# A change to a kernel

A Trainium2 kernel in raw Bass. Each change is traced through the code before it is run; then its result is given, and at the end why.

## The kernel

This version passes the check below. Parts that the changes do not touch are left out, as marked.

~~~python
import concourse.bass as bass
from concourse import mybir
from contextlib import ExitStack
import numpy as np
def sandwich_kernel(nc, x, w_in, offsets, amplitudes, sharpness, ln1_w, ln1_b, w_qkv, w_proj,
                    ln2_w, ln2_b, gate_w, gate_b, w1, w2, out):
    fp32, bf16 = mybir.dt.float32, mybir.dt.bfloat16
    ALU, ACT, AX = mybir.AluOpType, mybir.ActivationFunctionType, mybir.AxisListType
    B, L, D = x.shape
    P = 128
    T = B * L
    TT = T // P
    H = offsets.shape[0]
    NK = offsets.shape[1]
    DH = D // H
    SCALE = float(np.float32(1.0) / np.sqrt(np.float32(DH)))
    EPS = 1e-5
    E, _, HID = w1.shape
    HC = HID // P
    U = B * H
    QB = L // P
    N = 512
    G = T // N
    TG = N // P
    LEAST = -3.0e38
    PAIRS = H // 2
    RUNS = [(0, 3, 0), (3, 2, 1), (5, 1, 2)]
    KR = 6 * DH
    QK_DMAS = 2 * len(RUNS)
    REL = 2 * L - 1
    TAW = 2 * L - P
    VM = 32
    NS = -(-((T - E) // P + E) // 4) * 4
    tokens_dram = nc.dram_tensor("tokens", (T, D), fp32, kind="Internal").ap()
    moe_dram = nc.dram_tensor("moe_out", (T + NS * P, D), fp32, kind="Internal").ap()
    parts_dram = [nc.dram_tensor(f"parts{a}", (2, 3, D, T), bf16, kind="Internal").ap() for a in range(2)]
    maxima_dram = nc.dram_tensor("maxima_rows", (2, 3 * QB, P), bf16, kind="Internal").ap()
    bias_dram = nc.dram_tensor("bias_rows", (H, 2 * L), fp32, kind="Internal").ap()
    with ExitStack() as ctx:
        def sb(name, shape, dt=fp32):
            return ctx.enter_context(nc.sbuf_tensor(name, shape, dt))
        def sem(name):
            return ctx.enter_context(nc.semaphore(name))
# ... lines 44 to 47 left out
        v_nat = sb("v_nat", [P, TT, D])
        q_rows = sb("q_rows", [P, 2, T], bf16)
        k_rows = sb("k_rows", [P, 2, T], bf16)
        tables = sb("tables", [P, 4096])
        bias_tab = tables[:, 0:2 * TAW].rearrange("p (s c) -> p s c", s=2)
        qb_rows = tables[:, 0:T].bitcast(bf16).rearrange("p (s n) -> p s n", s=2)
        kb_rows = tables[:, T:2 * T].bitcast(bf16).rearrange("p (s n) -> p s n", s=2)
        NT = 4
        logit = sb("logit", [P, NT, L])
        prob_mem = sb("prob_mem", [P, 2 * QB * L])
        prob = prob_mem[:, :].rearrange("p (s k q) -> p s k q", s=2, k=QB)
        bias_e = prob_mem[:, 0:4096].rearrange("p (t n) -> p t n", t=2)
        rel_pos = prob_mem[:, 4096:6144]
        bias_row = prob_mem[:, 6144:6144 + N]
        parts = prob_mem[:, 8192:14336].bitcast(bf16).rearrange("p (s t n) -> p s t n", s=2, t=3)
        rest = prob_mem[:, 14336:16384].rearrange("p (r s n) -> p r s n", r=2, s=2)
        WE = 2 * HID
        at = [0]
        def inside(n):
            at[0] += n
            return prob_mem[:, at[0] - n:at[0]]
        slot_rows = inside(4 * D).rearrange("p (r d) -> p r d", r=4)
        slot_feat = inside(4 * P).rearrange("p (r n) -> p r n", r=4)
        hidden = inside(2 * HID).rearrange("p (r c n) -> p r c n", r=2, c=HC)
        w_ring = inside(4 * WE).rearrange("p (r w) -> p r w", r=4)
        y_ring = inside(4 * D).rearrange("p (r d) -> p r d", r=4)
        has_place = inside(TT * P // 2).bitcast(bf16).rearrange("p (t n) -> p t n", t=TT)
        assert at[0] <= 2 * QB * L
        v_ring = sb("v_ring", [P, 2, TT, VM])
        o_ring = sb("o_ring", [P, 2, L // 4])
        w_in_nat = sb("w_in_nat", [P, 3, D])
        w_in_t = sb("w_in_t", [P, 3, D])
        w_qkv_sb = sb("w_qkv_sb", [P, 3, D])
        w_proj_sb = sb("w_proj_sb", [P, D])
        gate_w_sb = sb("gate_w_sb", [P, E])
        gate_b_sb = sb("gate_b_sb", [P, E])
        w_moe = sb("w_moe", [P, E, 2 * HID])
        ln_par = sb("ln_par", [P, 4])
        bias_par = sb("bias_par", [P, 3, 2])
        neg_sharp = sb("neg_sharp", [P, 2])
        amp_sel = sb("amp_sel", [P, 2, VM])
        ident = sb("ident", [P, P])
        ident_b = sb("ident_b", [P, P], bf16)
        eps_col = sb("eps_col", [P, 1])
        order = sb("order", [P, E])
        stats = sb("stats", [P, TT, 6])
        meanvar = sb("meanvar", [P, TT, 2])
# ... lines 95 to 106 left out
        before = sb("before", [P, P], bf16)
# ... lines 108 to 134 left out
        bank = ctx.enter_context(nc.psum_tensor("bank", [P, 8, N], fp32))
        SA = [bank[:, 0:2, :], bank[:, 2:4, :]]
        SB = [bank[:, 4, :], bank[:, 5, :]]
        AV = [bank[:, 6, :], bank[:, 7, :]]
        def spread_ap(ap, *dims):
            return bass.AP(ap.tensor, ap.offset, [list(ap.ap[0])] + [list(d) for d in dims])
        x_loaded = [sem(f"x_loaded{g}") for g in range(G)]
        bias_loaded = sem("bias_loaded")
# ... lines 143 to 197 left out
        proj_mm = sem("proj_mm")
        proj_added = sem("proj_added")
        x_added = sem("x_added")
        gate_mm = sem("gate_mm")
        gate_step = sem("gate_step")
        moe_consts_ready = sem("moe_consts_ready")
        tokens_stored = sem("tokens_stored")
        rank_mm = sem("rank_mm")
        numbers_ready = sem("numbers_ready")
        numbers_mm = sem("numbers_mm")
        gather_known = sem("gather_known")
        expert_known = sem("expert_known")
        slots_loaded = [sem(f"slots_loaded{n}") for n in range(4)]
        slot_t_mm = sem("slot_t_mm")
        slot_t_ready = sem("slot_t_ready")
        tokens_known = sem("tokens_known")
        w_ready = sem("w_ready")
        up_mm = sem("up_mm")
        gelu_done = sem("gelu_done")
        down_mm = sem("down_mm")
        y_ready = sem("y_ready")
        y_scattered = [sem(f"y_scattered{n}") for n in range(4)]
        y_loaded = [sem(f"y_loaded{g}") for g in range(G)]
        y_added = sem("y_added")
        out_ready = sem("out_ready")
        out_stored = sem("out_stored")
        past_wait_dve = sem("past_wait_dve")
        past_wait_pool = sem("past_wait_pool")
        SHIFT_BY = "ADADADAD"
        shift_sem = {"D": shift_dve, "A": shift_act}
        def shift_count(i, l):
            who = SHIFT_BY[l % QB]
            per_body = 4 * SHIFT_BY.count(who)
            return i * per_body + sum(SHIFT_BY[m % QB] == who for m in range(l + 1))
        ACT_TILES = (2, 2, 2, 2, 1, 2)
        def act_tiles_before(n):
            return G * sum(ACT_TILES[:n])
        def dve_tiles_before(n):
            return n * TT - act_tiles_before(n)
        def norm_group_out(eng, n, g):
            eng.wait_ge(ln_out_dve, dve_tiles_before(n) + (g + 1) * (TG - ACT_TILES[n]))
            eng.wait_ge(ln_out_act, act_tiles_before(n) + (g + 1) * ACT_TILES[n])
        def use_of_block(u, qb):
            return u * (QB + 1) - 1 + (qb if qb < 3 else qb + 1)
        def use_of_maxima(u):
            return (u + 1) * (QB + 1) + 2
        LAST_MAXIMA = use_of_block(U, 0)
        AU = 2
# ... lines 246 to 248 left out
        def _(sp):
# ... lines 250 to 258 left out
            sp.dma_start(gate_w_sb[:], gate_w).then_inc(weights_loaded, 16)
            sp.dma_start(gate_b_sb[:], bass.AP(gate_b.tensor, gate_b.offset, [[0, P], [1, E]])).then_inc(weights_loaded, 16)
            for n, v in enumerate((ln1_w, ln1_b, ln2_w, ln2_b)):
                sp.dma_start(ln_par[:, n:n + 1], v.rearrange("(d o) -> d o", o=1)).then_inc(weights_loaded, 16)
            def store_bias():
                sp.wait_ge(bias_out, 1)
                for c in range(4):
                    sp.dma_start(bias_dram[:, c * N:(c + 1) * N], bias_row[VM * c:VM * c + H, :]).then_inc(bias_stored, 16)
            def store_parts(a, groups):
                for g in groups:
                    for s in range(2):
                        sp.wait_ge(part_lo[a], 2 * g + s + 1)
                        sp.dma_start(parts_dram[a][s, :, :, g * N:(g + 1) * N].rearrange("t p n -> p t n"),
                                     parts[:, s, :, g * N:(g + 1) * N]).then_inc(parts_stored[a], 16)
                    if a == 0 and g == 0:
                        store_bias()
                sp.wait_ge(parts_stored[a], 16 * 2 * (groups[-1] + 1))
            def rows_of(a, h, slot, q_dst, k_dst, loaded, tokens=slice(0, T)):
                for row, n, k_part in RUNS:
                    at = slice(row * DH, (row + n) * DH)
                    sp.dma_start(q_dst[at, slot, tokens],
                                 parts_dram[a][0, 0:n, bass.ds(h * DH, DH), tokens]).then_inc(loaded, 16)
                    k_src = parts_dram[a][1, k_part, bass.ds(h * DH, DH), tokens]
                    sp.dma_start(k_dst[at, slot, tokens],
                                 bass.AP(k_src.tensor, k_src.offset, [[0, n], [T, DH], [1, tokens.stop - tokens.start]])
                                 ).then_inc(loaded, 16)
            def first_rows(a):
                store_parts(a, range(G // 2))
                rows_of(a, 0, 0, q_rows, k_rows, first_loaded[a], slice(0, L))
                if a == 0:
                    sp.wait_ge(bias_stored, 16 * 4)
                    table_of(0, 0)
                store_parts(a, range(G // 2, G))
                rows_of(a, 0, 0, q_rows, k_rows, qk_loaded[a][0], slice(L, T))
            def table_of(h, slot):
                row = bias_dram[bass.ds(h, 1), 0:TAW]
                src = bass.AP(row.tensor, row.offset, [[1, P], [1, TAW]])
                sp.dma_start(bias_tab[:, slot, :], src).then_inc(tab_loaded[slot], 16)
            sp.wait_ge(ones_ready, 1)
# ... lines 298 to 304 left out
            def pair1(i):
                for hl in range(2):
                    h = 2 * i + hl
                    if True:
                        sp.wait_ge(sa_done[0], QB * B * (h + 1))
                        rows_of(0, h + 2, hl, q_rows, k_rows, qk_loaded[0][hl])
                        sp.wait_ge(max_done[0], QB * B * (h + 1))
                        table_of(h + 2, hl)
            pair1(0)
            with sp.Fori(1, PAIRS - 1) as i:
                pair1(i)
            first_rows(1)
            rows_of(1, 1, 1, q_rows, k_rows, qk_loaded[1][1])
            sp.wait_ge(kb_minus, 4)
            for h in range(2):
                rows_of(1, h, h, qb_rows, kb_rows, qkb_loaded[h])
            def maxima_of(u, slot, use, count_first=False):
                sp.wait_ge(max_done[1], use + 1)
                head_slot, b = (slot // B) % 2, slot % B
                sp.dma_start(maxima_dram[slot % 2], max_rows[:, slot % 2, :]).then_inc(mrow_stored, 16)
                sp.wait_ge(mrow_stored, 16 * (u + 1))
                sp.dma_start(qb_rows[KR:KR + 3, head_slot, b * L:(b + 1) * L],
                             maxima_dram[slot % 2].rearrange("(p q) c -> p (q c)", p=3)).then_inc(mrow_loaded[slot % 2], 16)
            maxima_of(0, 0, use_of_maxima(0))
            def pair2(i, first=False, last=False):
                for ul in range(4):
                    u = 4 * i + ul
                    if not (last and ul == 3):
                        use = LAST_MAXIMA if last and ul == 2 else use_of_maxima(u + 1)
                        maxima_of(u + 1, (ul + 1) % 4, use)
                    if ul % 2 == 0:
                        hb = 2 * i + ul // 2 + 1
                        slot = (ul // 2 + 1) % 2
                        if not (first and ul == 0):
                            sp.wait_ge(sb_done[1], 2 * QB * u)
                            if not (last and ul == 2):
                                rows_of(1, hb, slot, qb_rows, kb_rows, qkb_loaded[slot])
                        if not last:
                            sp.wait_ge(sa_done[1], use_of_block(u + AU - 1, QB - 1) + 1)
                            rows_of(1, hb + 1, 1 - slot, q_rows, k_rows, qk_loaded[1][1 - slot])
            pair2(0, first=True)
            with sp.Fori(1, PAIRS - 1) as i:
                pair2(i)
            pair2(PAIRS - 1, last=True)
            token_tiles = tokens_dram.rearrange("(t p) d -> p t d", p=P)
            for g in range(G):
                norm_group_out(sp, 4, g)
                sp.dma_start(token_tiles[:, g * TG:(g + 1) * TG, :], norm[:, g * TG:(g + 1) * TG, :]).then_inc(tokens_stored, 16)
            for n in range(4):
                sp.wait_ge(y_scattered[n], 16 * (NS // 4))
            moe_tiles = moe_dram[0:T].rearrange("(t p) d -> p t d", p=P)
            for g in range(G):
                sp.dma_start(norm[:, g * TG:(g + 1) * TG, :], moe_tiles[:, g * TG:(g + 1) * TG, :]).then_inc(y_loaded[g], 16)
            out_tiles = out.rearrange("b (t p) d -> p (b t) d", p=P)
            for g in range(G):
                sp.wait_ge(out_ready, g + 1)
                sp.dma_start(out_tiles[:, g * TG:(g + 1) * TG, :], norm[:, g * TG:(g + 1) * TG, :]).then_inc(out_stored, 16)
            sp.wait_ge(out_stored, 16 * G)
        @block.gpsimd
        def _(pool):
            steps = [0]
            def chain(ins):
                steps[0] += 1
                ins.then_inc(pool_step, 1)
                pool.wait_ge(pool_step, steps[0])
            nc.gpsimd.iota(rel_pos, [[-1, 2 * L]], base=L - 1, channel_multiplier=0,
                           allow_small_or_imprecise_dtypes=True).then_inc(consts_ready, 1)
            chain(nc.gpsimd.memset(ident[:], 0.0))
            chain(nc.gpsimd.affine_select(out=ident[:], in_=ident[:], compare_op=ALU.not_equal, fill=1.0, base=0,
                                          pattern=[[-1, P]], channel_multiplier=1))
            nc.gpsimd.tensor_copy(ident_b[:], ident[:]).then_inc(ident_ready, 1)
            nc.gpsimd.memset(eps_col[:], EPS).then_inc(ident_ready, 1)
            chain(nc.gpsimd.memset(amp_sel[:], 1.0))
            chain(nc.gpsimd.affine_select(out=amp_sel[:], in_=amp_sel[:], compare_op=ALU.is_ge, fill=0.0, base=0,
                                          pattern=[[P, 2], [-NK, VM]], channel_multiplier=1))
            nc.gpsimd.affine_select(out=amp_sel[:], in_=amp_sel[:], compare_op=ALU.is_ge, fill=0.0,
                                    base=NK - 1, pattern=[[-P, 2], [NK, VM]], channel_multiplier=-1).then_inc(mask_ready, 1)
            pool.wait_ge(ident_ready, 2)
            pool.wait_ge(mask_ready, 1)
            for rows in (q_rows, k_rows):
                chain(nc.gpsimd.memset(rows[32:64], 0.0))
                chain(nc.gpsimd.memset(rows[64:P], 0.0))
            chain(nc.gpsimd.memset(v_ring[:], 0.0))
            chain(nc.gpsimd.memset(v_ring[:, :, :, DH:DH + 1], 1.0))
            pool.sem_inc(ones_ready, 1)
            nc.gpsimd.iota(order[:], [[-1, E]], base=E, channel_multiplier=0,
                           allow_small_or_imprecise_dtypes=True).then_inc(consts_ready, 1)
            pool.wait_ge(consts_ready, 2)
            chain(nc.gpsimd.memset(onehot[:], 0.0))
            chain(nc.gpsimd.memset(ones_b[:], 1.0))
# ... lines 395 to 399 left out
            for dst, pattern, base, per_row in ((tile_start, [[P, NS + 1]], 0, 0), (tile_no, [[1, NS]], 0, 0),
                                                (next_tile_no, [[1, TT]], 1, 0), (row_no, [[0, 1]], 0, 1),
                                                (col_no, [[1, P]], 0, 0), (spare_no, [[P, NS]], P + T, 1)):
                chain(nc.gpsimd.iota(dst[:], pattern, base=base, channel_multiplier=per_row,
                                     allow_small_or_imprecise_dtypes=True))
            pool.sem_inc(moe_consts_ready, 1)
            def v_of(a, h, slot, wait):
                if wait:
                    pool.wait_ge(av_done[a], B * (h - 1))
                pool.sem_inc(past_wait_pool, 1)
                nc.gpsimd.tensor_copy(v_ring[:, slot, :, 0:DH],
                                      v_nat[:, :, bass.ds(h * DH, DH)]).then_inc(v_ready[a], 1)
            pool.wait_ge(v_evac[0], G)
            def pair1(i, first=False):
                for hl in range(2):
                    v_of(0, 2 * i + hl, hl, not first)
            pair1(0, first=True)
            with pool.Fori(1, PAIRS) as i:
                pair1(i)
            pool.wait_ge(max_done[0], QB * U)
            pool.wait_ge(v_ready[0], H)
            nc.gpsimd.memset(kb_rows[32:64], -1.0).then_inc(kb_minus, 1)
            pool.wait_ge(kb_minus, 1)
            nc.gpsimd.memset(kb_rows[64:P], 0.0).then_inc(kb_minus, 1)
            nc.gpsimd.memset(qb_rows[64:P], 0.0).then_inc(kb_minus, 1)
            pool.wait_ge(kb_minus, 3)
            nc.gpsimd.memset(qb_rows[32:64], 0.0).then_inc(kb_minus, 1)
            pool.wait_ge(kb_minus, 4)
            def split_maxima(u, slot):
                pool.wait_ge(max_done[1], use_of_block(u, QB - 1) + 1 if not isinstance(u, int) or u else QB)
                m, r = unit_max[:, slot, :], max_rest[:, slot]
                hi, mid, lo = (max_parts[:, slot, n * QB:(n + 1) * QB] for n in range(3))
                pool.sem_inc(past_wait_pool, 1)
                nc.gpsimd.tensor_copy(hi, m).then_inc(split_step, 1)
                pool.wait_ge(split_step, 4 * u + 1)
                nc.gpsimd.tensor_tensor(r[:, 0, :], m, hi, ALU.subtract).then_inc(split_step, 1)
                pool.wait_ge(split_step, 4 * u + 2)
                pool.sem_inc(past_wait_pool, 1)
                nc.gpsimd.tensor_copy(mid, r[:, 0, :]).then_inc(split_step, 1)
                pool.wait_ge(split_step, 4 * u + 3)
                nc.gpsimd.tensor_tensor(lo, r[:, 0, :], mid, ALU.subtract).then_inc(split_step, 1)
            pool.wait_ge(v_evac[1], G)
            pool.wait_ge(av_done[0], U)
            split_maxima(0, 0)
            split_maxima(1, 1)
            def pair2(i, first=False, last=False):
                for ul in range(4):
                    if ul % 2 == 0:
                        v_of(1, 2 * i + ul // 2, ul // 2, not first)
                    if not (last and ul >= 2):
                        split_maxima(4 * i + ul + AU, ul % 2)
            pair2(0, first=True)
            with pool.Fori(1, PAIRS - 1) as i:
                pair2(i)
            pair2(PAIRS - 1, last=True)
            pool.wait_ge(tokens_stored, 16 * G)
            def gather(j):
                nc.gpsimd.indirect_dma_start(out=slot_rows[:, j % 4, :], out_offset=None, in_=tokens_dram,
                                             in_offset=bass.IndirectOffsetOnAxis(ap=gather_u[:, j:j + 1], axis=0)
                                             ).then_inc(slots_loaded[j % 4], 16)
            pool.wait_ge(gather_known, 1)
            for j in range(4):
                gather(j)
            pool.wait_ge(tokens_known, 1)
            for j in range(NS):
                if j + 4 < NS:
                    pool.wait_ge(slot_t_mm, j + 1)
                    gather(j + 4)
                pool.wait_ge(y_ready, j + 1)
                nc.gpsimd.indirect_dma_start(out=moe_dram, out_offset=bass.IndirectOffsetOnAxis(ap=token_u[:, j:j + 1], axis=0),
                                             in_=y_ring[:, j % 4, :], in_offset=None).then_inc(y_scattered[j % 4], 16)
        @block.scalar
        def _(act):
            def norm_part(n, src, dst):
                act.wait_ge(ln_aggr, (n + 1) * TT)
                nc.scalar.activation(std[:], meanvar[:, :, 1], ACT.Sqrt, bias=eps_col[:, 0:1]).then_inc(ln_std, 1)
                act.wait_ge(ln_shift, n + 1)
                for g in range(G):
                    for t in range((g + 1) * TG - ACT_TILES[n], (g + 1) * TG):
                        nc.scalar.activation(dst[:, t, :], src[:, t, :], ACT.Identity, scale=rstd[:, t:t + 1],
                                             bias=shift_by[:, t:t + 1]).then_inc(ln_out_act, 1)
            def feature_major(a, par):
                for g in range(G):
                    act.wait_ge(tp_done, a * G + g + 1)
                    dst, src = feat[:, g * N:(g + 1) * N], bank[:, g, :]
                    if par is None:
                        nc.scalar.copy(dst, src).then_inc(feat_ready, 1)
                    else:
                        nc.scalar.activation(dst, src, ACT.Identity, scale=ln_par[:, par:par + 1],
                                             bias=ln_par[:, par + 1:par + 2]).then_inc(feat_ready, 1)
            def projections(a):
                for g in range(G):
# ... lines 492 to 516 left out
            def evacuate(a, u, slot, wait):
                act.wait_ge(av_done[a], u + 1)
                if wait:
                    act.wait_ge(unit_t_mm[a], u - 1)
                nc.scalar.copy(o_ring[:, slot, :], AV[slot][:, 0:L // 4]).then_inc(o_ready[a], 1)
            projections(0)
            def shift(i, l):
                if SHIFT_BY[l % QB] == "A":
                    act.wait_ge(max_done[0], 4 * QB * i + l + 1)
                    t = logit[:, l % NT, :]
                    nc.scalar.activation(t, t, ACT.Identity, scale=-1.0,
                                         bias=row_max[:, l % QB:l % QB + 1]).then_inc(shift_act, 1)
            def pair1(i, first=False, last=False):
                for l in range(4 * QB):
                    ul, qb = l // QB, l % QB
# ... lines 532 to 553 left out
            projections(1)
            def pair2(i, first=False, last=False):
                for ul in range(4):
                    u = 4 * i + ul
                    if not (first and ul < 2):
                        act.wait_ge(av_done[1], u - 1)
                    for kb in range(QB):
                        if kb == 3 and not (first and ul < 1):
                            evacuate(1, u - 1, (ul - 1) % 2, not (first and ul < 3))
                        for half in range(2):
                            act.wait_ge(sb_done[1], 8 * QB * i + 2 * (QB * ul + kb) + half + 1)
                            nc.scalar.activation(prob[:, ul % 2, kb, half * N:(half + 1) * N], SB[half],
                                                 ACT.Exp).then_inc(exp_done[1], 1)
# ... lines 567 to 572 left out
            feature_major(3, 2)
            def four_tiles(i, first=False):
                for n in range(4):
                    j = 4 * i + n
                    act.wait_ge(up_mm, j + 1)
                    if not (first and n < 2):
                        act.wait_ge(down_mm, j - 1)
                    nc.scalar.activation(hidden[:, n % 2, :, :], bank[:, 2 + n % 2, :].rearrange("p (c n) -> p c n", c=HC),
                                         ACT.Gelu_apprx_tanh).then_inc(gelu_done, 1)
# ... lines 582 to 586 left out
        def _(dve):
            dve.wait_ge(bias_loaded, 48)
            nc.vector.tensor_scalar(neg_sharp[:], bias_par[:, 2, :], -1.0, None, ALU.mult).then_inc(sharp_ready, 1)
            dve.wait_ge(sharp_ready, 1)
            nc.vector.tensor_tensor(neg_sharp[:], neg_sharp[:], bias_par[:, 2, :], ALU.min).then_inc(sharp_ready, 1)
            def norm_stats(n, src, before=None):
                for t in range(TT):
                    if before and t % TG == 0:
                        before(t // TG)
                    nc.vector.bn_stats(stats[:, t, :], src[:, t, :]).then_inc(ln_stats, 1)
                for t in range(TT):
                    dve.wait_ge(ln_stats, n * TT + t + 1)
                    nc.vector.bn_aggr(meanvar[:, t, :], stats[:, t, :]).then_inc(ln_aggr, 1)
            def norm_apply(n, src, dst, then=None):
                dve.wait_ge(ln_std, n + 1)
                nc.vector.reciprocal(rstd[:], std[:]).then_inc(ln_rstd, 1)
# ... lines 603 to 618 left out
            ins.then_inc(amp_ready, 1)
            def feature_major(a, par=None):
                for g in range(G):
                    dve.wait_ge(tp_done, a * G + g + 1)
                    dst, src = feat[:, g * N:(g + 1) * N], bank[:, g, :]
                    if par is None:
                        nc.vector.tensor_copy(dst, src).then_inc(feat_ready, 1)
                    else:
                        nc.vector.tensor_scalar(dst, src, ln_par[:, par:par + 1], ln_par[:, par + 1:par + 2],
                                                ALU.mult, ALU.add).then_inc(feat_ready, 1)
# ... lines 629 to 646 left out
            def scale_unit(a, u, h, b, slot):
                out_t = AV[slot][:, L // 4:L // 2].rearrange("p (s c m) -> p c s m", s=2, c=4)
                dve.wait_ge(unit_t_mm[a], u + 1)
                dve.sem_inc(past_wait_dve, 1)
                nc.vector.reciprocal(recip[:, slot], out_t[:, :, :, DH]).then_inc(unit_recip[a], 1)
                dve.wait_ge(unit_recip[a], u + 1)
                dve.sem_inc(past_wait_dve, 1)
                nc.vector.tensor_tensor(norm[:, b * QB:(b + 1) * QB, bass.ds(h * DH, DH)].rearrange("p (c s) j -> p c s j", s=2),
                                        out_t[:, :, :, 0:DH], spread_ap(recip[:, slot], [2, 4], [1, 2], [0, DH]),
                                        ALU.mult).then_inc(unit_scaled[a], 1)
            def shift(i, l):
                if SHIFT_BY[l % QB] == "D":
                    dve.wait_ge(max_done[0], 4 * QB * i + l + 1)
                    t = logit[:, l % NT, :]
                    nc.vector.tensor_scalar(t, t, row_max[:, l % QB:l % QB + 1], None, ALU.subtract).then_inc(shift_dve, 1)
            def pair1(i, first=False):
                for l in range(4 * QB):
                    s, qb = 4 * QB * i + l, l % QB
# ... lines 665 to 668 left out
                    if not (first and l < NT):
                        dve.wait_ge(sb_done[0], 2 * (s - NT) + 2)
                    dve.sem_inc(past_wait_dve, 1)
                    tab = bias_tab[:, head_slot, qb * P + L - 1:qb * P + L]
                    bias = bass.AP(tab.tensor, tab.offset, [list(tab.ap[0]), [-1, L]])
# ... lines 674 to 691 left out
            def add_x(g, ts):
                nc.vector.tensor_tensor(x_res[:, ts, :], x_res[:, ts, :], norm[:, ts, :], ALU.add).then_inc(x_added, 1)
# ... lines 694 to 701 left out
            def block_max(u, qb, use, slot):
                dve.wait_ge(sa_done[1], use + 1)
                nc.vector.tensor_reduce(unit_max[:, slot, qb:qb + 1], SA[use_parity[0]].rearrange("p a n -> p (a n)"),
                                        AX.X, ALU.max).then_inc(max_done[1], 1)
            use_parity = [0]
            def maxima_out(use, parity, slot, stored):
                dve.wait_ge(sa_done[1], use + 1)
                if stored is not None:
                    dve.wait_ge(mrow_stored, 16 * stored)
                nc.vector.tensor_copy(max_rows[:, slot, :],
                                      SA[parity][0:3 * QB, 0, 0:P // 2].bitcast(bf16)).then_inc(max_done[1], 1)
# ... lines 713 to 715 left out
            for qb in range(QB):
                use_parity[0] = use_of_block(1, qb) % 2
                block_max(1, qb, use_of_block(1, qb), 1)
                if qb == 2:
                    maxima_out(use_of_maxima(0), use_of_maxima(0) % 2, 0, None)
            def pair2(i, first=False, last=False):
                for ul in range(4):
                    u, lu = 4 * i + ul, ul + AU
                    done = last and ul >= 2
                    for qb in range(QB):
                        if not done:
                            use_parity[0] = use_of_block(lu, qb) % 2
                            block_max(u + AU, qb, use_of_block(u + AU, qb), ul % 2)
                        if qb == 2 and not (last and ul == 3):
                            use = LAST_MAXIMA if done else use_of_maxima(u + 1)
                            parity = (LAST_MAXIMA if done else use_of_maxima(lu - 1)) % 2
                            maxima_out(use, parity, (ul + 1) % 2, None if first and ul == 0 else u)
                    if not (first and ul == 0):
                        scale_unit(1, u - 1, 2 * i + (ul - 1) // 2, (ul - 1) % 2, (ul - 1) % 2)
# ... lines 735 to 739 left out
            def add_projection(g):
                ts = slice(g * TG, (g + 1) * TG)
                dve.wait_ge(proj_mm, g + 1)
                nc.vector.tensor_tensor(y_res[:, ts, :], y_res[:, ts, :],
                                        bank[:, 4 + g, :].rearrange("p (t d) -> p t d", t=TG), ALU.add).then_inc(proj_added, 1)
                dve.wait_ge(proj_added, g + 1)
# ... lines 746 to 748 left out
            def chain(ins):
                n[0] += 1
                ins.then_inc(gate_step, 1)
                dve.wait_ge(gate_step, n[0])
# ... lines 753 to 783 left out
            chain(nc.vector.tensor_tensor(in_tile[:], at_least[:, :, 0:NS], at_least[:, :, 1:NS + 1], ALU.subtract))
            nc.vector.tensor_scalar(numbers[:, :, 0, :], in_tile[:], row_no[:, 0:1], None, ALU.mult).then_inc(numbers_ready, 1)
            nc.vector.tensor_tensor(numbers[:, :, 1, :], in_tile[:], spread_ap(next_tile_no[:, :], [1, TT], [0, NS]),
                                    ALU.mult).then_inc(numbers_ready, 1)
            dve.wait_ge(numbers_mm, 1)
            chain(nc.vector.tensor_copy(slot_token[:], bank[:, 7, 0:NS]))
            chain(nc.vector.scalar_tensor_tensor(slot_token[:], bank[:, 7, NS:2 * NS], float(P), slot_token[:], ALU.mult, ALU.add))
            nc.vector.tensor_scalar(gather_u[:], slot_token[:], -float(P), 0.0, ALU.add, ALU.max).then_inc(gather_known, 1)
            chain(nc.vector.scalar_tensor_tensor(unused[:], slot_token[:], 0.0, spare_no[:], ALU.is_le, ALU.mult))
            nc.vector.scalar_tensor_tensor(token_u[:], slot_token[:], -float(P), unused[:], ALU.add, ALU.add).then_inc(tokens_known, 1)
            chain(nc.vector.tensor_tensor(end_tile[:], first_tile[:], tiles_of[:], ALU.add))
            chain(nc.vector.tensor_tensor(ended[:], spread_ap(end_tile[:, :, :], [0, NS], [1, E]),
                                          spread_ap(tile_no[:, :], [1, NS], [0, E]), ALU.is_le))
            chain(nc.vector.tensor_reduce(expert_f[:], ended[:], AX.X, ALU.add))
            chain(nc.vector.tensor_scalar(expert_f[:], expert_f[:], float(E - 1), None, ALU.min))
            nc.vector.tensor_copy(expert_u[:], expert_f[:]).then_inc(expert_known, 1)
            dve.wait_ge(expert_known, 1)
            dve.wait_ge(moe_loaded, 16 * (1 + E))
            def weights(i, n, first):
                j = 4 * i + n
                e = dve.value_load(expert_u[0:1, bass.ds(j, 1)], min_val=0, max_val=E - 1)
                if not first:
                    dve.wait_ge(down_mm, j - 3)
                    dve.sem_inc(past_wait_dve, 1)
                nc.vector.tensor_copy(w_ring[:, n, :], w_moe[:, bass.ds(e, 1), :].rearrange("p o w -> p (o w)")).then_inc(w_ready, 1)
            def result(i, n, first):
                j = 4 * i + n
                dve.wait_ge(down_mm, j + 1)
                if not first:
                    dve.wait_ge(y_scattered[n], 16 * i)
                    dve.sem_inc(past_wait_dve, 1)
                nc.vector.tensor_copy(y_ring[:, n, :], bank[:, 4 + n % 2, 0:D]).then_inc(y_ready, 1)
            def features(i, n):
                j = 4 * i + n
                dve.wait_ge(slot_t_mm, j + 1)
                if not (isinstance(j, int) and j < 4):
                    dve.wait_ge(up_mm, j - 3)
                dve.sem_inc(past_wait_dve, 1)
                nc.vector.tensor_scalar(slot_feat[:, n, :], bank[:, n % 2, 0:P], ln_par[:, 2:3], ln_par[:, 3:4],
                                        ALU.mult, ALU.add).then_inc(slot_t_ready, 1)
            def four_tiles(i, first=False, last=False):
                for n in range(4):
                    if not (last and n == 3):
                        features(i + (n + 1) // 4, (n + 1) % 4)
                    if not (last and n >= 2):
                        weights(i + (n + 2) // 4, (n + 2) % 4, first and n < 2)
                    if n:
                        result(i, n - 1, first)
                    elif not first:
                        result(i - 1, 3, isinstance(i, int) and i == 1)
            for n in range(2):
                weights(0, n, True)
            features(0, 0)
            four_tiles(0, first=True)
            four_tiles(1)
            with dve.Fori(2, NS // 4 - 1) as i:
                four_tiles(i)
            four_tiles(NS // 4 - 1, last=True)
            result(NS // 4 - 1, 3, False)
            def add_experts(g):
                ts = slice(g * TG, (g + 1) * TG)
                dve.wait_ge(y_loaded[g], 16)
                nc.vector.tensor_tensor(y_res[:, ts, :], y_res[:, ts, :], norm[:, ts, :], ALU.add).then_inc(y_added, 1)
                dve.wait_ge(y_added, g + 1)
            norm_stats(5, y_res, add_experts)
            def add_out(g, ts):
                nc.vector.tensor_tensor(norm[:, ts, :], x_res[:, ts, :], norm[:, ts, :], ALU.add).then_inc(out_ready, 1)
            norm_apply(5, y_res, norm, add_out)
        @block.tensor
        def _(pe):
            pe.wait_ge(ident_ready, 1)
            pe.wait_ge(w_in_loaded, 16)
            for c in range(3):
                ins = nc.tensor.transpose(bank[:, 4, c * D:(c + 1) * D], w_in_nat[:, c, :], ident[:])
            ins.then_inc(w_t_mm, 1)
            def transposes(a, src, wait):
                for g in range(G):
                    wait(g)
                    for tt in range(TG):
                        ins = nc.tensor.transpose(bank[:, g, tt * P:(tt + 1) * P], src[:, g * TG + tt, :], ident[:])
                    ins.then_inc(tp_done, 1)
            def bias_rows():
                pe.wait_ge(feat_ready, G)
                pe.wait_ge(amp_ready, 1)
                pe.wait_ge(bias_exp, 2)
                for t in range(2):
                    for c in range(4):
                        ins = nc.tensor.matmul(bank[VM * c:VM * (c + 1), 3, :], amp_sel[:, t, :],
                                               bias_e[:, t, c * N:(c + 1) * N],
                                               start=(t == 0), stop=(t == 1), tile_position=(0, VM * c))
                ins.then_inc(bias_mm, 1)
            def projections(a, wq, wk, wv):
                for g in range(G):
                    cols = slice(g * N, (g + 1) * N)
                    pe.wait_ge(feat_ready, a * G + g + 1)
                    if g >= 2:
                        pe.wait_ge(part_rest[a], 2 * g - 3)
                    nc.tensor.matmul(bank[:, 4 + 2 * (g % 2), :], wq, feat[:, cols], start=True, stop=True).then_inc(q_mm[a], 1)
                    if g >= 2:
                        pe.wait_ge(part_rest[a], 2 * g - 2)
                    nc.tensor.matmul(bank[:, 5 + 2 * (g % 2), :], wk, feat[:, cols], start=True, stop=True).then_inc(k_mm[a], 1)
                    if a == 0 and g == G - 1:
                        pe.wait_ge(bias_out, 1)
                    for tt in range(TG):
                        t = g * TG + tt
                        ins = nc.tensor.matmul(bank[:, g, tt * P:(tt + 1) * P], feat[:, t * P:(t + 1) * P], wv,
                                               start=True, stop=True)
                    ins.then_inc(v_mm[a], 1)
# ... lines 892 to 896 left out
            def to_natural(a, u, slot, wait):
                pe.wait_ge(o_ready[a], u + 1)
                if wait:
                    pe.wait_ge(unit_scaled[a], u - 1)
                for half in range(2):
                    ins = nc.tensor.transpose(AV[slot][:, L // 4 + half * P:L // 4 + (half + 1) * P],
                                              o_ring[:, slot, half * P:(half + 1) * P], ident[:])
                ins.then_inc(unit_t_mm[a], 1)
            def scores_a(slot, head_slot, b, qb, sem_done):
                lhs = q_rows[:, head_slot, b * L + qb * P:b * L + (qb + 1) * P]
                for j in range(2):
                    ins = nc.tensor.matmul(SA[slot][:, j, :], lhs,
                                           k_rows[:, head_slot, b * L + j * N:b * L + (j + 1) * N], start=True, stop=True)
                ins.then_inc(sem_done, 1)
            def weigh_v(a, ul, kb, last_inc):
                head_slot, b = (ul // B) % 2, ul % B
                W = L // 4
                for c in range(4):
                    ins = nc.tensor.matmul(AV[ul % 2][VM * c:VM * (c + 1), 0:W], v_ring[:, head_slot, b * QB + kb, :],
                                           prob[:, ul % 2, kb, c * W:(c + 1) * W], start=(kb == 0), stop=(kb == QB - 1),
                                           tile_position=(0, VM * c))
                if last_inc:
                    ins.then_inc(av_done[a], 1)
            def before_av(a, i, ul, guard_bank):
                u = 4 * i + ul
                if ul % 2 == 0:
                    pe.wait_ge(v_ready[a], 2 * i + ul // 2 + 1)
                if guard_bank:
                    pe.wait_ge(unit_scaled[a], u - 1)
            pe.wait_ge(part_rest[0], 2 * G)
            pe.wait_ge(v_evac[0], G)
            def block_a(i, l, first):
                s = 4 * QB * i + l
                ul, qb = l // QB, l % QB
                if first and l == 0:
                    pe.wait_ge(first_loaded[0], 16 * QK_DMAS)
                elif l % (2 * QB) == (QB if first and l < 2 * QB else 0):
                    pe.wait_ge(qk_loaded[0][(ul // B) % 2], 16 * QK_DMAS * (i + 1 + l // (4 * QB)))
                if not (first and l < 2):
                    pe.wait_ge(max_done[0], s - 1)
                scores_a(l % 2, (ul // B) % 2, ul % B, qb, sa_done[0])
            def pair1(i, first=False, last=False):
                for l in range(4 * QB):
                    ul, qb = l // QB, l % QB
# ... lines 941 to 974 left out
            pe.wait_ge(v_evac[1], G)
            def block_a2(lu, qb, use, guard, loads=None):
                if loads is not None:
                    pe.wait_ge(qk_loaded[1][(lu // B) % 2], 16 * QK_DMAS * loads)
                if guard:
                    pe.wait_ge(max_done[1], use - 1)
                parity = (qb if lu == 0 else use_of_block(lu, qb)) % 2
                scores_a(parity, (lu // B) % 2, lu % B, qb, sa_done[1])
            def maxima_t(u, use, parity, slot):
                pe.wait_ge(split_step, 4 * u + 4)
                pe.wait_ge(max_done[1], use - 1)
                nc.tensor.transpose(SA[parity][0:3 * QB, 0, 0:P // 2].bitcast(bf16), max_parts[:, slot, :],
                                    ident_b[:]).then_inc(sa_done[1], 1)
# ... lines 988 to 992 left out
            for qb in range(QB):
                block_a2(1, qb, use_of_block(1, qb), True)
                if qb == 2:
                    maxima_t(0, use_of_maxima(0), use_of_maxima(0) % 2, 0)
            def pair2(i, first=False, last=False):
                for ul in range(4):
                    u, lu = 4 * i + ul, ul + AU
                    head_slot, b = ul // B, ul % B
                    done = last and ul >= 2
                    if b == 0:
                        pe.wait_ge(qkb_loaded[head_slot], 16 * QK_DMAS * (i + 1))
                    pe.wait_ge(mrow_loaded[ul % 2], 16 * (2 * i + ul // 2 + 1))
                    for kb in range(QB):
                        lhs = kb_rows[:, head_slot, b * L + kb * P:b * L + (kb + 1) * P]
                        for half in range(2):
                            if not (first and ul == 0 and kb == 0):
                                pe.wait_ge(exp_done[1], 8 * QB * i + 2 * (QB * ul + kb) + half - 1)
                            nc.tensor.matmul(SB[half], lhs, qb_rows[:, head_slot, b * L + half * N:b * L + (half + 1) * N],
                                             start=True, stop=True).then_inc(sb_done[1], 1)
                        if not done:
                            block_a2(lu, kb, use_of_block(u + AU, kb), True,
                                     i + 1 + lu // 4 if kb == 0 and lu % 2 == 0 else None)
                        if kb == 2 and not (last and ul == 3):
                            maxima_t(u + 1, LAST_MAXIMA if done else use_of_maxima(u + 1),
                                     (LAST_MAXIMA if done else use_of_maxima(lu - 1)) % 2, (ul + 1) % 2)
                        if kb < 2:
                            if not (first and ul == 0):
                                pe.wait_ge(exp_done[1], 2 * (8 * (4 * i + ul - 1) + kb + 6) + 2)
                                weigh_v(1, (ul - 1) % 4, kb + 6, kb == 1)
                        else:
                            if kb == 2:
                                before_av(1, i, ul, not (first and ul < 2))
                            pe.wait_ge(exp_done[1], 2 * (8 * (4 * i + ul) + kb - 2) + 2)
                            weigh_v(1, ul, kb - 2, False)
                        if kb == 6 and not (first and ul == 0):
                            to_natural(1, u - 1, (ul - 1) % 2, not (first and ul < 3))
            pair2(0, first=True)
            with pe.Fori(1, PAIRS - 1) as i:
                pair2(i)
            pair2(PAIRS - 1, last=True)
# ... lines 1033 to 1037 left out
            for g in range(G):
                pe.wait_ge(feat_ready, 2 * G + g + 1)
                for tt in range(TG):
                    t = g * TG + tt
                    ins = nc.tensor.matmul(bank[:, 4 + g, tt * P:(tt + 1) * P], feat[:, t * P:(t + 1) * P], w_proj_sb[:],
                                           start=True, stop=True)
                ins.then_inc(proj_mm, 1)
            transposes(3, norm, lambda g: norm_group_out(pe, 4, g))
            pe.wait_ge(proj_added, G)
            for t in range(TT):
                pe.wait_ge(feat_ready, 3 * G + t // TG + 1)
                ins = nc.tensor.matmul(bank[:, 7, t * E:(t + 1) * E], feat[:, t * P:(t + 1) * P], gate_w_sb[:], start=True, stop=True)
            ins.then_inc(gate_mm, 1)
            pe.wait_ge(gate_step, 6)
            out_tiles_e = bank[:, 6, 0:(TT + 1) * E]
            nc.tensor.matmul(out_tiles_e, before[:], onehot[:].rearrange("p t e -> p (t e)"), start=True, stop=False)
            for t in range(TT):
                ins = nc.tensor.matmul(out_tiles_e[:, (t + 1) * E:], ones_b[:], spread_ap(onehot[:, t, :], [0, TT - t], [1, E]),
                                       start=False, stop=(t == TT - 1))
            ins.then_inc(rank_mm, 1)
            pe.wait_ge(numbers_ready, 3)
            for t in range(TT):
                ins = nc.tensor.matmul(bank[:, 7, 0:2 * NS], has_place[:, t, :], numbers[:, t].rearrange("p a j -> p (a j)"),
                                       start=(t == 0), stop=(t == TT - 1))
            ins.then_inc(numbers_mm, 1)
            pe.wait_ge(feat_ready, 4 * G)
            def sorted_rows(i, n):
                j = 4 * i + n
                pe.wait_ge(slots_loaded[n], 16 * (i + 1))
                if not (isinstance(j, int) and j < 2):
                    pe.wait_ge(slot_t_ready, j - 1)
                nc.tensor.transpose(bank[:, n % 2, 0:P], slot_rows[:, n, :], ident[:]).then_inc(slot_t_mm, 1)
            def up(i, n, first):
                j = 4 * i + n
                pe.wait_ge(w_ready, j + 1)
                pe.wait_ge(slot_t_ready, j + 1)
                if not (first and n < 2):
                    pe.wait_ge(gelu_done, j - 1)
                for c in range(HC):
                    ins = nc.tensor.matmul(bank[:, 2 + n % 2, c * P:(c + 1) * P], w_ring[:, n, c * P:(c + 1) * P],
                                           slot_feat[:, n, :], start=True, stop=True)
                ins.then_inc(up_mm, 1)
            def down(i, n, first):
                j = 4 * i + n
                pe.wait_ge(gelu_done, j + 1)
                if not first:
                    pe.wait_ge(y_ready, j - 1)
                for c in range(HC):
                    ins = nc.tensor.matmul(bank[:, 4 + n % 2, 0:D], hidden[:, n % 2, c, :],
                                           w_ring[:, n, HID + c * D:HID + (c + 1) * D], start=(c == 0), stop=(c == HC - 1))
                ins.then_inc(down_mm, 1)
            def four_tiles(i, first=False, last=False):
                for n in range(4):
                    if not (last and n == 3):
                        sorted_rows(i + (n + 1) // 4, (n + 1) % 4)
                    up(i, n, first)
                    if n:
                        down(i, n - 1, first and n < 3)
                    elif not first:
                        down(i - 1, 3, False)
            sorted_rows(0, 0)
            four_tiles(0, first=True)
            with pe.Fori(1, NS // 4 - 1) as i:
                four_tiles(i)
            four_tiles(NS // 4 - 1, last=True)
            down(NS // 4 - 1, 3, False)
_INS = ['L0_attn_x', 'L0_attn_w_in', 'L0_attn_kernel_offsets', 'L0_attn_kernel_amplitudes', 'L0_attn_kernel_sharpness',
        'L0_ffn_ln1_w', 'L0_ffn_ln1_b', 'L0_ffn_w_qkv', 'L0_ffn_w_proj', 'L0_ffn_ln2_w', 'L0_ffn_ln2_b',
        'L0_ffn_gate_w', 'L0_ffn_gate_b', 'L0_ffn_w1', 'L0_ffn_w2']
def kernel(**inputs):
    import numpy as _np
    import concourse.bacc as _bacc
    from concourse import mybir as _mybir
    from concourse.bass_utils import run_bass_kernel_spmd as _run
    nc = _bacc.Bacc("TRN2", target_bir_lowering=False, num_devices=1)
    arrays, args = {}, []
    for name in _INS:
        a = _np.ascontiguousarray(inputs[name])
        arrays[f"in_{name}_dram"] = a
        args.append(nc.dram_tensor(f"in_{name}_dram", a.shape, _mybir.dt.from_np(a.dtype), kind="ExternalInput").ap())
    shape = inputs['L0_attn_x'].shape
    args.append(nc.dram_tensor("out_dram", shape, _mybir.dt.float32, kind="ExternalOutput").ap())
# ... lines 1120 to 1123 left out
~~~

## The check

Each version is built for the chip and then run in the instruction-level simulator with its race detector on. The run must end, and the outputs must be finite and agree with the reference within bounds. A version can fail by a data race, a semaphore race, a deadlock, NaN or inf, wrong values, a read of memory that it has not written, or a refusal by the build. The simulator fills memory that was never written with NaN and refuses most reads of bytes that still belong to an earlier tile. The race detector takes semaphore waits and drains, with what follows from them, as order. Queue order serves between TensorE's matmuls and transposes, except in the row-tile case below; on another engine it does not order a compute instruction's write after an earlier compute instruction's read, whatever the distance. It also counts as data races, when nothing orders them, two engines on one PSUM bank and 32-partition quadrant, reads included; two matmuls from different row tiles of one tiling mode into one bank and quadrant; and two Pool instructions in which different Q7 cores both read or both write the same 16 partitions, the cores being counted from each operand's start partition. A wait on an engine's compute instruction covers its earlier compute instructions. Most reads of SBUF or PSUM bytes last written under another tensor's name are refused, padding included.

## Change 1, to the kernel above

~~~diff
--- before.py
+++ after.py
@@ -66,11 +66,11 @@
         def inside(n):
             at[0] += n
             return prob_mem[:, at[0] - n:at[0]]
-        slot_rows = inside(4 * D).rearrange("p (r d) -> p r d", r=4)
+        slot_rows = inside(NS * D).rearrange("p (j d) -> p j d", j=NS)
         slot_feat = inside(4 * P).rearrange("p (r n) -> p r n", r=4)
         hidden = inside(2 * HID).rearrange("p (r c n) -> p r c n", r=2, c=HC)
         w_ring = inside(4 * WE).rearrange("p (r w) -> p r w", r=4)
-        y_ring = inside(4 * D).rearrange("p (r d) -> p r d", r=4)
+        slot_y = inside(NS * D).rearrange("p (j d) -> p j d", j=NS)
         has_place = inside(TT * P // 2).bitcast(bf16).rearrange("p (t n) -> p t n", t=TT)
         assert at[0] <= 2 * QB * L
         v_ring = sb("v_ring", [P, 2, TT, VM])
@@ -216,7 +216,7 @@
         gelu_done = sem("gelu_done")
         down_mm = sem("down_mm")
         y_ready = sem("y_ready")
-        y_scattered = [sem(f"y_scattered{n}") for n in range(4)]
+        y_scattered = sem("y_scattered")
         y_loaded = [sem(f"y_loaded{g}") for g in range(G)]
         y_added = sem("y_added")
         out_ready = sem("out_ready")
@@ -350,8 +350,7 @@
             for g in range(G):
                 norm_group_out(sp, 4, g)
                 sp.dma_start(token_tiles[:, g * TG:(g + 1) * TG, :], norm[:, g * TG:(g + 1) * TG, :]).then_inc(tokens_stored, 16)
-            for n in range(4):
-                sp.wait_ge(y_scattered[n], 16 * (NS // 4))
+            sp.wait_ge(y_scattered, 16 * NS)
             moe_tiles = moe_dram[0:T].rearrange("(t p) d -> p t d", p=P)
             for g in range(G):
                 sp.dma_start(norm[:, g * TG:(g + 1) * TG, :], moe_tiles[:, g * TG:(g + 1) * TG, :]).then_inc(y_loaded[g], 16)
@@ -454,20 +453,22 @@
             pair2(PAIRS - 1, last=True)
             pool.wait_ge(tokens_stored, 16 * G)
             def gather(j):
-                nc.gpsimd.indirect_dma_start(out=slot_rows[:, j % 4, :], out_offset=None, in_=tokens_dram,
+                if j >= 4:
+                    pool.wait_ge(slots_loaded[j % 4], 16 * (j // 4))
+                nc.gpsimd.indirect_dma_start(out=slot_rows[:, j, :], out_offset=None, in_=tokens_dram,
                                              in_offset=bass.IndirectOffsetOnAxis(ap=gather_u[:, j:j + 1], axis=0)
                                              ).then_inc(slots_loaded[j % 4], 16)
+            AHEAD = 8
             pool.wait_ge(gather_known, 1)
-            for j in range(4):
+            for j in range(AHEAD):
                 gather(j)
             pool.wait_ge(tokens_known, 1)
             for j in range(NS):
-                if j + 4 < NS:
-                    pool.wait_ge(slot_t_mm, j + 1)
-                    gather(j + 4)
+                if j + AHEAD < NS:
+                    gather(j + AHEAD)
                 pool.wait_ge(y_ready, j + 1)
                 nc.gpsimd.indirect_dma_start(out=moe_dram, out_offset=bass.IndirectOffsetOnAxis(ap=token_u[:, j:j + 1], axis=0),
-                                             in_=y_ring[:, j % 4, :], in_offset=None).then_inc(y_scattered[j % 4], 16)
+                                             in_=slot_y[:, j, :], in_offset=None).then_inc(y_scattered, 16)
         @block.scalar
         def _(act):
             def norm_part(n, src, dst):
@@ -806,13 +807,12 @@
                     dve.wait_ge(down_mm, j - 3)
                     dve.sem_inc(past_wait_dve, 1)
                 nc.vector.tensor_copy(w_ring[:, n, :], w_moe[:, bass.ds(e, 1), :].rearrange("p o w -> p (o w)")).then_inc(w_ready, 1)
-            def result(i, n, first):
+            def result(i, n):
                 j = 4 * i + n
                 dve.wait_ge(down_mm, j + 1)
-                if not first:
-                    dve.wait_ge(y_scattered[n], 16 * i)
-                    dve.sem_inc(past_wait_dve, 1)
-                nc.vector.tensor_copy(y_ring[:, n, :], bank[:, 4 + n % 2, 0:D]).then_inc(y_ready, 1)
+                dve.sem_inc(past_wait_dve, 1)
+                nc.vector.tensor_copy(slot_y[:, bass.ds(j, 1), :].rearrange("p o d -> p (o d)"),
+                                      bank[:, 4 + n % 2, 0:D]).then_inc(y_ready, 1)
             def features(i, n):
                 j = 4 * i + n
                 dve.wait_ge(slot_t_mm, j + 1)
@@ -828,18 +828,17 @@
                     if not (last and n >= 2):
                         weights(i + (n + 2) // 4, (n + 2) % 4, first and n < 2)
                     if n:
-                        result(i, n - 1, first)
+                        result(i, n - 1)
                     elif not first:
-                        result(i - 1, 3, isinstance(i, int) and i == 1)
+                        result(i - 1, 3)
             for n in range(2):
                 weights(0, n, True)
             features(0, 0)
             four_tiles(0, first=True)
-            four_tiles(1)
-            with dve.Fori(2, NS // 4 - 1) as i:
+            with dve.Fori(1, NS // 4 - 1) as i:
                 four_tiles(i)
             four_tiles(NS // 4 - 1, last=True)
-            result(NS // 4 - 1, 3, False)
+            result(NS // 4 - 1, 3)
             def add_experts(g):
                 ts = slice(g * TG, (g + 1) * TG)
                 dve.wait_ge(y_loaded[g], 16)
@@ -1066,7 +1065,7 @@
                 pe.wait_ge(slots_loaded[n], 16 * (i + 1))
                 if not (isinstance(j, int) and j < 2):
                     pe.wait_ge(slot_t_ready, j - 1)
-                nc.tensor.transpose(bank[:, n % 2, 0:P], slot_rows[:, n, :], ident[:]).then_inc(slot_t_mm, 1)
+                nc.tensor.transpose(bank[:, n % 2, 0:P], slot_rows[:, bass.ds(j, 1), :].rearrange("p o d -> p (o d)"), ident[:]).then_inc(slot_t_mm, 1)
             def up(i, n, first):
                 j = 4 * i + n
                 pe.wait_ge(w_ready, j + 1)
~~~

### Trace

1. Hunks in the diff's order.
 - `slot_rows` becomes `[P, NS, D]` and `y_ring` becomes `slot_y` `[P, NS, D]`, both inside `prob_mem`. Later carved views move.
 - `y_scattered` changes from four semaphores to one.
 - SP waits once, for `16 * NS`.
 - Pool: `gather(j)` writes `slot_rows[:, j, :]` and waits on `slots_loaded[j % 4]` from j = 4. `AHEAD = 8` replaces 4, the `slot_t_mm` wait goes, and the scatter reads `slot_y[:, j, :]`.
 - DVE `result`: loses its `y_scattered` wait and writes `slot_y` at `bass.ds(j, 1)`.
 - DVE loop: `four_tiles(1)` is folded into `Fori(1, NS // 4 - 1)`.
 - PE: `sorted_rows` transposes from `slot_rows[:, bass.ds(j, 1), :]`.

2. Sizes. The PSUM shapes and eight key blocks imply L = 1024, QB = 8, D = 128, B = 2, T = 2048, TT = 16 and G = 4. `bank[:, 2 + n % 2, :]` of 512 columns split by `c=HC` gives HC = 4, HID = 512 and WE = 1024. E is not printed. With E = 8, NS = ceil((2040 // 128 + 8) / 4) * 4 = ceil(23 / 4) * 4 = 24.

3. Does the carve fit? In fp32 columns: `slot_rows` 0–3072, `slot_feat` to 3584, `hidden` to 4608, `w_ring` to 8704, `slot_y` to 11776, `has_place` (16 * 128 / 2 = 1024) to 12800. The assert limit is 16384. In general the sum is 6656 + 256 * NS, so NS up to 38 passes, which also covers E = 16 (NS = 32). The allocation of `prob_mem` itself does not change.

4. Do the moved views land on bytes still in use? `has_place` and `slot_y` now sit in prob slot 1 (from 8192), last read by PE's `weigh_v` for unit `U - 1`; `has_place` was in slot 0.
 - The writer of `has_place` is in left-out lines. PE's wait on `numbers_ready` 3 follows its `rank_mm` increment, but the unseen write's own wait cannot be quoted.
 - Its content, a place per token, depends on ranks. Gate logits already come from PE after all attention matmuls, so a write that depends on them is behind the last `weigh_v`.
 - `slot_y` is written after `down_mm`, far later. The second half of `w_ring` is written after DVE's `numbers_mm` wait.
 - `parts` and `rest` overlap 8192–12800 but belong to the projection phases, before the second attention's `prob` writes.

5. Do gathers now hit live bytes at 512–3072? Pool runs `pool.wait_ge(tokens_stored, 16 * G)` and then `gather_known`. DVE increments `gather_known` after `dve.wait_ge(numbers_mm, 1)`, which covers every earlier PE read of `prob`, and PE had waited for ACT's `exp_done`. PE's `has_place` reads are complete too, and that view does not overlap `slot_rows` anyway.

6. Can increments of two gathers mix on one semaphore? Gathers 0..3 go to four semaphores.
 - Gather 4 waits `slots_loaded[0]` >= 16, and gather 7 waits `slots_loaded[3]` >= 16.
 - In the loop, trip j = 0 runs gather 8, waiting `slots_loaded[0]` >= 32, which gather 4 completes. Trip j = 15 runs gather 23, waiting `slots_loaded[3]` >= 80, exactly five earlier gathers. Trips 16..23 gather nothing.
 - The Trainium skill's DMA page warns that two in-flight DMAs on one semaphore can satisfy an intermediate wait too early. Here each semaphore has at most one gather in flight, so PE's `slots_loaded[n]` >= 16 * (i + 1) is met only by gather 4i + n and those before it.

7. Is the removed `slot_t_mm` wait missed? It protected a slot from being overwritten before PE's transpose. Each gather now has its own row group and nothing rewrites it. DVE still waits on `slot_t_mm` in `features`, so the semaphore keeps a user.

8. Single `y_scattered`: several scatters may be in flight, their increments interleaved. The only printed wait is `sp.wait_ge(y_scattered, 16 * NS)` = 384, the sum of all 24 scatters. No subset reaches it, so that DMA warning does not bite. `tokens_stored` and `out_stored` use the same total-only form. A value of 384 is also below what `qk_loaded[1][0]` reaches (96 * 8).

9. Do unordered scatters clash in `moe_dram`? Real slots carry distinct token rows. Empty ones get -P + spare_no = T + j * P + p, distinct across j and p. Before the change scatters 0..3 were already mutually unordered, so distinct rows were already relied upon; the new overlap, scatter j with j + 4, is just as disjoint. Final row T + 24 * P - 1 lies inside `T + NS * P`.

10. DVE `result` without the scatter wait: `slot_y[j]` is written once and read by scatter j after `pool.wait_ge(y_ready, j + 1)`. There is no WAR to guard. Its PSUM source `bank[:, 4 + n % 2, 0:D]` still waits `down_mm` >= j + 1, and PE's reuse waits `y_ready` >= j - 1. The output is fp32 SBUF.

11. DVE loop by hand, NS = 24.
 - `four_tiles(0)`: results 0, 1, 2; weights 2, 3, 4, 5; features 1, 2, 3, 4.
 - `Fori(1, 5)`, i = 1: n = 0 gives features 5, weights 6 (`down_mm` >= 3), result j = 4 * 0 + 3 = 3; then results 4, 5, 6. i = 4 gives results 15..18, features up to 20 and weights up to 21.
 - `four_tiles(5, last=True)`: results 19..22, then result 23.
 All 24 appear once, in order. The special case for i == 1 existed only for the dropped wait value, so folding it loses nothing.

12. Deadlock? Could Pool stall before a scatter that something needs? Its extra waits are on its own issued gathers, whose completion needs no engine. DVE no longer waits on scatters. For j = 0: gather 0, PE transpose, `features`, `up`, Gelu, `down`, `result`, scatter. PE issues `up(0,0)` after `sorted_rows(0,1)`, which needs only gather 1, already issued. Middle trip j = 12: Pool waits for gather 16, then issues gather 20, then waits `y_ready` 13, independent of Pool's later work. No cycle.

13. Dynamic operands. `slot_y[:, bass.ds(j, 1), :].rearrange("p o d -> p (o d)")` has the form of the existing `w_moe[:, bass.ds(e, 1), :]` read, now as an output. `v_of` and `scale_unit` already use loop expressions as `bass.ds` indices, the latter in a DVE output. On PE, the printed code had loop-dependent waits but no loop-dependent address. The new read is in SBUF, starts at partition 0, is contiguous over 128 fp32 columns and aligned at 512-byte multiples. Its range in the loop is j = 5 (i = 1, n = 0) to 20 (i = 4, n = 3), inside NS. The Trainium skill does not say that TensorE rejects a register-held SBUF address, and no printed line forbids it. This remains a residual build risk.

14. Is `norm` safe when SP reloads it? All `y_scattered` increments follow Pool's `tokens_stored` wait, so the stores that read `norm` have landed. PE's transposes of `norm` precede `gate_mm`, hence the gathers. The one total wait carries the same order as the four did.

15. Coverage of reads: `slot_rows[j]` is fully gathered before its transpose, since `gather_u` is clamped at 0 and every row gets data. `slot_y[j]` receives all 128 columns on all partitions before its scatter. All T rows of `moe_dram` are scattered before the load. Everything is written through `prob_mem`, so no foreign tensor name arises.

16. Weighing. No fault was found. The riskiest access is PE's register-addressed transpose from `slot_rows`; `pe.wait_ge(slots_loaded[n], 16 * (i + 1))` together with the new `pool.wait_ge(slots_loaded[j % 4], 16 * (j // 4))` closes its data and semaphore order. The forecast is a pass, with small residual weight on a build refusal.

Verdict before the run: it passes the check (chance of passing: 88 in 100).

### Result

The version was refused by the build.

~~~text
AssertionError: a register-held lhsT / LDWEIGHTS address is not supported with float32 operands
  line 851, in sandwich_kernel: @block.tensor
  line 1100, in _: four_tiles(i)
  line 1091, in four_tiles: sorted_rows(i + (n + 1) // 4, (n + 1) % 4)
  line 1068, in sorted_rows: nc.tensor.transpose(bank[:, n % 2, 0:P], slot_rows[:, bass.ds(j, 1), :].rearrange("p o d -> p (o d)"), ident[:]).then_inc(slot_t_mm, 1)
~~~

## Trying a fix

The message refuses a register-held `lhsT` address with float32 operands. In `nc.tensor.transpose` the data operand is the stationary one, and `slot_rows` is fp32. Change 1 replaced `slot_rows[:, n, :]`, whose index is a Python integer, by `slot_rows[:, bass.ds(j, 1), :]` with `j = 4 * i + n`. Inside `pe.Fori(1, NS // 4 - 1)` `i` is a loop register, so the address is too. Step 13 left this as a residual risk. A repair has to give each transpose a build-time address while keeping NS row groups. Unrolling that one loop with `range` does so; a ring indexed by `n` would undo the change. No other printed TensorE operand there depends on `i`: `w_ring`, `slot_feat` and `hidden` use `n`. The DVE use of `bass.ds(j, 1)` is no `lhsT`.

~~~diff
--- before.py
+++ after.py
@@ -1097,5 +1097,5 @@
             sorted_rows(0, 0)
             four_tiles(0, first=True)
-            with pe.Fori(1, NS // 4 - 1) as i:
+            for i in range(1, NS // 4 - 1):
                 four_tiles(i)
             four_tiles(NS // 4 - 1, last=True)
~~~

With integer `i`, `bass.ds(j, 1)` is a fixed address, the form that `sorted_rows(0, 0)` already traced. The same tiles run in the same order with the same wait counts, so no semaphore total changes, and no SBUF is added. The PE program grows by a few unrolled bodies. The remaining risk is a second fault hidden by the refusal, such as DVE's register-held `slot_y` output or the left-out writer of `has_place`; both look sound, so a pass is likely. Chance of passing: 88 in 100.

The patched version passed the check.

The run confirms that fixed addresses satisfy the build and that the rest of change 1 passes the check; the patched version was not run on a chip. The patch cures the fault for the check and gives up only PE's rolled loop. "a ring indexed by `n` would undo the change" is too strong: `slot_y` and the single `y_scattered` would stay. "both look sound" rests partly on a guess at the left-out writer of `has_place`.

## Why change 1 failed

The rule comes from the builder: a float32 stationary operand needs an address known at build time. The Trainium skill's TensorE page gives a transpose as `in.T @ identity`, which puts the data in the stationary place. Before the change `slot_rows[:, n, :]` kept that address constant inside the register loop, where only wait values followed `i`.

On a chip. The build refuses this version, so no program exists and nothing reaches a chip.

The trace in hindsight. Step 13 reached the exact operand and let it go: it noted that on PE "the printed code had loop-dependent waits but no loop-dependent address", then said "no printed line forbids it" and left the access as a residual build risk. Its precedents were `bass.ds` operands of DVE and Pool, which say nothing of a TensorE stationary operand in fp32.

The printed code held a hint. Each expert's weights are chosen by a register, yet DVE copies them into `w_ring[:, n, :]` first, and PE reads only static slots. Step 13 counted "128 fp32 columns" but never asked which place of the transpose the data takes, or whether the dtype matters to a register-held address. Step 16 named the right access as riskiest but answered it with semaphore order, which has no bearing on operand legality.

The order arguments of steps 6 and 11 hold with the assumed E = 8. The patched version keeps both, since unrolling PE's loop changes neither the tiles' order nor a wait count. Step 4 is wrong that `rest` overlaps columns 8192–12800: it is `prob_mem[:, 14336:16384]`, so of the two only `parts` overlaps them. That slip has no part in the refusal.

To carry over. When a change moves a loop-dependent index into a TensorE operand, check whether that operand is the stationary one (a transpose's data is) and whether it is fp32: this build refuses a register-held address there, whatever DVE or Pool accept.
